# A change to a kernel

A Trainium2 kernel in raw Bass for eight cores. Each change is traced through the code before it is run; then its result is given, and at the end why.

## The inputs

From the reference program:

~~~python
kernel_name = 'mk_seq_postln_d1_jaxref_1024_44a54b'
def setup_inputs(seed: int = 0):
    np.random.seed(seed)
    _w = jnp.asarray
    def _L0_attn_setup():
        import jax, jax.numpy as jnp
        import numpy as np
        import math
        B, T, D = (4, 2048, 1024)
        H = 16
        HD = D // H
        LAT = 128
        ROPE = 32
        EPS = 1e-06
        def rms_norm(x, g):
            rms = jnp.sqrt(jnp.mean(x * x, axis=-1, keepdims=True) + EPS)
            return g * (x / rms)
        key = jax.random.key(seed)
        ks = jax.random.split(key, 7)
        s = lambda fan_in: 1.0 / math.sqrt(fan_in)
        x = jax.random.normal(ks[0], (B, T, D), dtype=jnp.float32)
        Wq = jax.random.normal(ks[1], (D, D), dtype=jnp.float32) * s(D)
        Wkv = jax.random.normal(ks[2], (D, LAT), dtype=jnp.float32) * s(D)
        Wk = jax.random.normal(ks[3], (LAT, H * ROPE), dtype=jnp.float32) * s(LAT)
        Wv = jax.random.normal(ks[4], (LAT, H * (HD - ROPE)), dtype=jnp.float32) * s(LAT)
        Wo = jax.random.normal(ks[5], (D, D), dtype=jnp.float32) * s(D)
        q_g = jnp.ones((HD,), dtype=jnp.float32)
        k_g = jnp.ones((ROPE,), dtype=jnp.float32)
        return {'x': x, 'Wq': Wq, 'Wkv': Wkv, 'Wk': Wk, 'Wv': Wv, 'Wo': Wo, 'q_g': q_g, 'k_g': k_g}
    _L0_attn_in = _L0_attn_setup()
    def _L0_ffn_setup():
        import jax, jax.numpy as jnp
        import numpy as np
        HIDDEN = 1024
        INNER = 4096
        def _weight_quant(w):
            scale = 1.0 / jnp.clip(jnp.mean(jnp.abs(w)), 1e-05)
            wq = jnp.clip(jnp.round(w * scale), -1.0, 1.0) / scale
            return w + jax.lax.stop_gradient(wq - w)
        def _act_quant(x):
            scale = 127.0 / jnp.clip(jnp.max(jnp.abs(x), axis=-1, keepdims=True), 1e-05)
            xq = jnp.clip(jnp.round(x * scale), -128.0, 127.0) / scale
            return x + jax.lax.stop_gradient(xq - x)
        def _bitlinear(x, w):
            return jnp.einsum('bsi,oi->bso', _act_quant(x), _weight_quant(w))
        key = jax.random.key(seed)
        k0, k1, k2, k3 = jax.random.split(key, 4)
        x = jax.random.normal(k0, (4, 2048, HIDDEN), dtype=jnp.float32)
        w_gate = jax.random.normal(k1, (INNER, HIDDEN), dtype=jnp.float32) / np.sqrt(HIDDEN)
        w_up = jax.random.normal(k2, (INNER, HIDDEN), dtype=jnp.float32) / np.sqrt(HIDDEN)
        w_down = jax.random.normal(k3, (HIDDEN, INNER), dtype=jnp.float32) / np.sqrt(INNER)
        return {'x': x, 'w_gate': w_gate, 'w_up': w_up, 'w_down': w_down}
    _L0_ffn_in = _L0_ffn_setup()
    _d = {
        "L0_attn_x": _L0_attn_in["x"],
        "L0_attn_Wq": _L0_attn_in["Wq"],
        "L0_attn_Wkv": _L0_attn_in["Wkv"],
        "L0_attn_Wk": _L0_attn_in["Wk"],
        "L0_attn_Wv": _L0_attn_in["Wv"],
        "L0_attn_Wo": _L0_attn_in["Wo"],
        "L0_attn_q_g": _L0_attn_in["q_g"],
        "L0_attn_k_g": _L0_attn_in["k_g"],
        "L0_ffn_w_gate": _L0_ffn_in["w_gate"],
        "L0_ffn_w_up": _L0_ffn_in["w_up"],
        "L0_ffn_w_down": _L0_ffn_in["w_down"],
    }
    _x0 = _d["L0_attn_x"]
    _d["L0_attn_x"] = jax.random.normal(jax.random.fold_in(jax.random.key(seed), 1), (4, 4096, 1024), dtype=_x0.dtype)
    del _x0
    return _d
~~~

## The kernel

This version passes the check below. Parts that the changes do not touch are left out, as marked.

~~~python
import numpy as np
import concourse.bass as bass
import concourse.mybir as mybir
from contextlib import ExitStack
from concourse.bass_utils import run_bass_kernel_spmd
F32 = mybir.dt.float32
BF16 = mybir.dt.bfloat16
FP8 = mybir.dt.float8e4
I8 = mybir.dt.int8
AF = mybir.ActivationFunctionType
ALU = mybir.AluOpType
AX = mybir.AxisListType.X
# ... lines 13 to 15 left out
OWN = 2048
INNER = 4096
# ... lines 18 to 26 stand in the diff
W_UP = [s for io in range(8) for s in (io, 8 + io)]
W_DOWN = [16 + s for s in range(8)]
class Group:
    def __init__(self, bank, before, late):
        self.done = 0
        self.bank = bank
        self.before = before
        self.out = before + 1
        self.late = late
# ... lines 36 to 39 left out
        self.late = set()
# ... lines 41 to 59 left out
        self.stored = [0, 0]
# ... lines 61 to 63 left out
class Plan:
# ... lines 65 to 69 left out
        self.wready = {}
        self.build()
    def add(self, kind, **of):
        self.steps.append((kind, of))
# ... lines 74 to 76 left out
    def build(self):
        add, ring, count = self.add, self.ring, self.count
        order = []
# ... lines 80 to 89 left out
        slot_of = {}
        landed, used = [0] * 11, [0] * 11
# ... lines 92 to 98 stand in the diff
            kind, a, j = it
            if k >= 9:
# ... lines 101 to 121 left out
        def item_due(lead=2.0):
            if st["item"] >= len(order):
                return False
            it = order[st["item"]]
# ... lines 126 to 132 stand in the diff
                g = ring.take()
                add("mean", a=st["mean"], g=g)
                self.finish(g)
                ring.give(g)
                st["mean"] = None
            it = order[st["item"]]
            st["item"] += 1
            kind, a, b = it
            prefetch()
            k, m = slot_of[it if kind != "keep" else ("sum", a, b)]
            used[k] += 1
            eng = "ACT" if kind == "sum" and b % 2 and st["acts"] else "DVE"
            if eng == "DVE":
                st["dve"] = max(st["dve"], st["now"]) + (2.3 if kind == "sum" else 2.8)
            if kind == "sum":
                add("sum", a=a, b=b, k=k, m=m, eng=eng, abs=st["abs"])
                if eng == "ACT":
                    st["abs"] = (k, used[k])
                else:
                    st["dsum"] = (k, used[k])
                if b == 15:
# ... lines 154 to 172 stand in the diff
                lend.add(k)
                slots.append(k)
            prefetch()
        def withdraw(ks):
            for k in ks:
                lend.discard(k)
                if k in slots:
                    slots.remove(k)
# ... lines 181 to 189 left out
        def use(b):
# ... lines 191 to 217 left out
        old = None
        for p in range(16):
# ... lines 220 to 254 left out
            old = q
# ... lines 256 to 276 left out
        wo_pend = []
# ... lines 278 to 286 left out
        def wo_ln1(ti):
            def project(fh):
                g = ring.take()
                add("wo", ti=ti, fh=fh, g=g)
                self.finish(g)
                ring.give(g)
                self.wo_out[2 * ti + fh] = g
# ... lines 294 to 312 stand in the diff
                if of["gi"] == 0:
# ... lines 314 to 332 stand in the diff
                        if old and not ffn_on[0]:
                            add("den", **old)
                        add("score", pair=1, **of)
                        add("exp", **of)
                        if old and ffn_on[0]:
                            add("den", **old)
                        if old:
                            after_den(old)
                        pend.append(of)
                        n += 1
                        n_step[0] = n
# ... lines 344 to 357 stand in the diff
                ring.late.add(b)
            att_over[0] = True
            while wo_pend:
                wo_step(1)
# ... lines 362 to 380 stand in the diff
                k = wslot(n)
                while wlist[n] not in self.wready:
                    stream_step()
                add("wload", slab=wlist[n], k=k, read=w_read[k], first=w_landed[k] == 0,
                    used=tuple(used))
                w_landed[k] += 1
                w_of[n] = (k, w_landed[k])
                nwl[0] += 1
# ... lines 389 to 400 left out
        def up(u, hs, tiles, between=(), early=None):
# ... lines 402 to 406 left out
            for at, (io, i) in enumerate(order_up):
                if io not in pairs:
# ... lines 409 to 414 left out
                    if io >= 4:
                        try_prologue(u + 1)
# ... lines 417 to 423 stand in the diff
                    g = ring.take()
                    for part in range(2):
                        add("up", u=u, i=i, part=part, w=kk[w], g=g)
                        if early and (at == 14 and (w or part) or at == 15):
# ... lines 428 to 433 stand in the diff
                    if w == 0:
                        k = n_u[0] % 2
# ... lines 436 to 444 left out
                def rest(k=k, g=gs[1], g0=gs[0], i=i, io=io):
                    half = io // 2 - 2
                    stored = hs.stored[half] if hs.index < 2 and i == 1 and io >= 4 else 0
# ... lines 448 to 460 left out
        def tile_parts(u, hs, i):
# ... lines 462 to 470 left out
            def stored(q):
# ... lines 472 to 478 left out
            def first():
# ... lines 480 to 486 left out
        def quant_parts(u, hs, tiles, by_tile=False):
# ... lines 488 to 503 left out
            order = [(q, i) for i in tiles for q in range(4)] if by_tile else [
# ... lines 505 to 509 left out
        def down(u, hs, tiles, out, between=()):
# ... lines 511 to 513 left out
            for fh in range(2):
                acc = {i: ring.take() for i in tiles}
                for kk in range(4):
# ... lines 517 to 522 left out
                    if fh == 0 and kk == 3:
                        for i in tiles:
                            hs.loads[i] += 1
                            add("x1load", u=u, i=i, hs=hs.index, read=hs.read[1],
                                stored=hs.stored[i])
# ... lines 528 to 548 left out
            def store(i, n):
# ... lines 550 to 555 left out
        def ffn():
            add("swgu")
            setA, setB = HSet(0), HSet(1)
            u = 0
# ... lines 560 to 571 stand in the diff
                u += 1
            wlist[nw[0] + 16:] = (W_UP + W_DOWN) * (7 - u) + W_DOWN
            before = None
            for v in range(u, 8):
                hs = (setA, setB)[(v - u) % 2]
# ... lines 577 to 584 stand in the diff
                if before is not None:
                    between, out = quant_parts(before[0], before[1], (0, 1))
                yield from up(v, hs, (0, 1), between)
# ... lines 588 to 596 left out
        ffn_on = [False]
        ffn_it = None
        credit = 0.0
        xo_on = False
        for part in attention():
# ... lines 602 to 614 stand in the diff
                ffn_it = ffn()
                ffn_on[0] = True
            if ffn_it is not None:
# ... lines 618 to 626 left out
class Waits:
# ... lines 628 to 630 left out
    def wait_ge(self, sem, value):
        if value > self.passed.get(id(sem), 0):
            self.passed[id(sem)] = value
            self.engine.wait_ge(sem, value)
def build_nc():
# ... lines 636 to 646 left out
    dhf = nc.dram_tensor("hflag", [128, 1], F32, kind="ExternalInput").ap()
# ... lines 648 to 651 left out
    P = Plan()
    steps = P.steps
    es = ExitStack()
    with es:
        sem = lambda n: es.enter_context(nc.semaphore(n))
# ... lines 657 to 667 stand in the diff
        wabs = sb("wabs", [128, 48], F32)
        xsA = sb("xsA", [128, 16], F32)
        xsT = sb("xsT", [128, 16], F32)
        xsC = sb("xsC", [128, 16], F32)
# ... lines 672 to 675 left out
        qb = sb("qb", [128, 2048], F32)
        pvb = sb("pvb", [128, 512], F32)[:]
# ... lines 678 to 681 left out
        PSr = ps_sc.rearrange("p (j n) -> p j n", j=4)
# ... lines 683 to 686 left out
        S = sb("S", [128, 8192], F32)
# ... lines 688 to 692 left out
        wbuf4 = [rv(10240 + 1024 * k, 1024) for k in range(NW)]
# ... lines 694 to 709 left out
        woef = S[:, 2048:4096].bitcast(BF16)
        r_t = [S[:, 4096:5120], sb("r_t1", [128, D], F32)[:]]
        n_t = S[:, 5120:6144]
# ... lines 713 to 718 stand in the diff
        ab = lambda name, shape, dt: att.enter_context(nc.sbuf_tensor(name, shape, dt))
# ... lines 720 to 723 left out
        PT = [PTs[:, 2048 * k:2048 * k + 2048] for k in range(NPT)]
        fw.append(PTs[:, 0:4096].bitcast(F32))
        PTr = [p.rearrange("p (j n) -> p j n", j=4) for p in PT]
# ... lines 727 to 732 stand in the diff
        hqT = [[hAE, hA[0][:, 0:2048].bitcast(BF16)], [hBE, hB[0][:, 0:2048].bitcast(BF16)], h1T]
        x1 = [[h[1][:, 2048 + 1024 * i:3072 + 1024 * i] for i in range(2)] for h in (hA, hB)]
        x1.append(x1one)
        s_small, s_wp, s_wo = sem("small_in"), sem("wproj_in"), sem("wo_in")
        s_const, s_gq = sem("constants"), sem("gq_negM")
        s_ld = [sem(f"stream_in{k}") for k in range(11)]
        s_used = [sem(f"stream_used{k}") for k in range(11)]
        s_x = [sem(f"x_in{k}") for k in range(4)]
        s_wq = [sem(f"wq_in{k}") for k in range(4)]
        s_wst, s_fi = sem("weight_stats"), sem("quantized")
        s_fqo = [sem(f"quant_out{k}") for k in range(3)]
        s_wk = sem("work_group")
        s_free = [sem(f"bank_empty{b}") for b in range(8)]
# ... lines 746 to 752 stand in the diff
        s_xo = [sem("xo_in0"), sem("xo_in1")]
        s_x1 = [sem("x1_out0"), sem("x1_out1")]
# ... lines 755 to 761 stand in the diff
        s_dn = sem("down_block")
        s_x1l = [[sem(f"x1_in{a}{i}") for i in range(2)] for a in range(3)]
        s_y = sem("normed2")
        s_Y = [[sem(f"y_out{a}{i}") for i in range(2)] for a in range(3)]
        def tensor_program(pe):
            w = Waits(pe)
            def empty(g):
                if g.late and g.bank < 4:
                    w.wait_ge(s_exp, 640)
                elif g.late:
                    w.wait_ge((s_den, s_pvc)[g.bank - 4], 16)
                elif not g.before:
                    w.wait_ge(s_pair["p3"], P.pair_uses[3])
                w.wait_ge(s_free[g.bank], g.before)
            for kind, o in steps:
# ... lines 777 to 786 left out
                elif kind == "qmm":
                    g, c5, gi = o["g"], o["c5"], o["gi"]
# ... lines 789 to 834 left out
                elif kind == "mean":
                    g, a = o["g"], o["a"]
                    w.wait_ge(s_const, 5)
# ... lines 838 to 841 left out
                elif kind == "score":
                    n, tc, gi, sc, stc = o["n"], o["tc"], o["gi"], o["sc"], o["stc"]
                    if n == 0:
# ... lines 845 to 851 stand in the diff
                        mm = pe.matmul(
                            ps_sc[:, j * 512 + stc:j * 512 + 512],
# ... lines 854 to 857 left out
                    mm.then_inc(s_sc, 1)
                elif kind == "den":
                    n, sc, stc = o["n"], o["sc"], o["stc"]
# ... lines 861 to 867 stand in the diff
                                  stop=(sc == o["smax"] - 1), skip_group_check=True,
                                  tile_position=(0, 32 * j))
                elif kind == "pv":
                    n, gi, sc, stc = o["n"], o["gi"], o["sc"], o["stc"]
                    if sc == 0:
                        w.wait_ge(s_pvc, 4 * o["tc"] + gi)
                    j0 = sc // 2
                    vt = (2 * (j0 // 4) + sc % 2) * 4 + j0 % 4
                    for j in range(4):
                        h = vt * 512 + (4 * gi + j) * 32
                        mm = pe.matmul(ps_pv[32 * j:32 * j + 32, stc:512], vtok[:, h:h + 32],
                                       PT[n % NPT][:, j * 512 + stc:j * 512 + 512],
                                       start=(sc == 0), stop=(sc == o["smax"] - 1),
                                       skip_group_check=True, tile_position=(0, 32 * j))
                    mm.then_inc(s_pv, 1)
# ... lines 883 to 889 stand in the diff
                        mm = pe.matmul(bank[g.bank], outcT[:, a:a + 128],
# ... lines 891 to 893 left out
                elif kind == "up":
                    g, u, i = o["g"], o["u"], o["i"]
                    k, m = o["w"]
                    if o["part"] == 0:
                        w.wait_ge(s_xqT[i], 16 * (u + 1))
                        w.wait_ge(s_wf[k], 16 * m)
# ... lines 900 to 924 left out
        def scalar_program(act):
            w = Waits(act)
            n_th = 0
            for kind, o in steps:
# ... lines 929 to 933 left out
                elif kind == "lnexpk":
# ... lines 935 to 941 left out
                    act.activation(rsb[0], rsb[0], AF.Exp, scale=-0.5).then_inc(s_rsk, 1)
                elif kind == "lnexpq":
# ... lines 944 to 950 left out
                    act.activation(rsb[1], rsb[1], AF.Exp, scale=-0.5).then_inc(s_rsq, 1)
                elif kind == "sum" and o["eng"] == "ACT":
                    k, n = o["k"], 16 * o["a"] + o["b"]
                    w.wait_ge(s_ld[k], 16 * o["m"])
                    w.wait_ge(s_wk, P.proj_done)
                    if o["abs"]:
                        w.wait_ge(s_used[o["abs"][0]], o["abs"][1])
                    act.activation(junk, fw[k], AF.Abs,
# ... lines 959 to 980 stand in the diff
                    w.wait_ge(s_xs, o["u"] + 1)
                    w.wait_ge(s_wk, P.proj_done)
                    w.wait_ge(s_used[P.abs[0]], P.abs[1])
# ... lines 984 to 989 left out
        def vector_program(dve):
            w = Waits(dve)
            n_vec = 0
            n_agg = n_am = 0
            s_of, agg_of = {}, {}
            w.wait_ge(s_small, 48)
            dve.scalar_tensor_tensor(gq, gcol[:, 0:1], 0.125, gcol[:, 1:2],
                                     ALU.mult, ALU.mult).then_inc(s_gq, 1)
            dve.tensor_mul(grow[:, 0:32], grow[:, 0:32], grow[:, 32:64]).then_inc(s_gq, 1)
            w.wait_ge(s_gq, 2)
            dve.tensor_reduce(negM, grow[:, 0:32], AX, ALU.max,
                              apply_absolute_value=True).then_inc(s_gq, 1)
# ... lines 1002 to 1007 stand in the diff
                    w.wait_ge(s_ld[k], 16 * o["m"])
                    dve.tensor_reduce(wabs[:, n:n + 1], fw[k], AX, ALU.add,
                                      apply_absolute_value=True).then_inc(s_used[k], 1)
                elif kind == "wsum":
                    a = o["a"]
                    if o["abs"]:
                        w.wait_ge(s_used[o["abs"][0]], o["abs"][1])
                    w.wait_ge(s_used[o["dsum"][0]], o["dsum"][1])
                    dve.tensor_reduce(wsum[:, a:a + 1], wabs[:, 16 * a:16 * a + 16], AX,
                                      ALU.add).then_inc(s_wst, 1)
                elif kind == "mean":
                    g, a = o["g"], o["a"]
                    w.wait_ge(s_wk, g.done)
                    dve.tensor_scalar(swb[:, a:a + 1], bank[g.bank][:, 0:1],
                                      1.0 / float(INNER * D), 1e-5, ALU.mult,
# ... lines 1023 to 1035 stand in the diff
                                      saturate=False).then_inc(s_fi, 1)
                elif kind == "kvout":
# ... lines 1038 to 1051 left out
                elif kind == "qout":
                    g, a = o["g"], (o["c5"] // 2) * 2048 + o["gi"] * 512
                    w.wait_ge(s_rsq, o["n"] + 1)
                    dve.scalar_tensor_tensor(qn[:, a:a + 512], wide[g.bank][:, 0:512], gq[:, 0:1],
# ... lines 1056 to 1077 stand in the diff
                    w.wait_ge(s_wk, g.done)
                    w.wait_ge(s_xo[ti % 2], 16 * (ti // 2 + 1))
                    dve.tensor_add(half, bank[g.bank], half).then_inc(s_free[g.bank], 1)
                elif kind == "stats1":
                    ti = o["ti"]
                    rt = r_t[ti % 2]
                    for hh in range(2):
                        g = P.wo_out[2 * ti + hh]
                        w.wait_ge(s_free[g.bank], g.out)
                        dve.bn_stats(st6[:, 6 * hh:6 * hh + 6],
                                     rt[:, hh * 512:hh * 512 + 512]).then_inc(s_vec, 1)
                        n_vec += 1
                    w.wait_ge(s_vec, n_vec)
# ... lines 1091 to 1093 left out
                elif kind == "norm1":
# ... lines 1095 to 1097 left out
                    dve.tensor_scalar(rt, rt, mv[:, 0:1], mv[:, 2:3], ALU.subtract,
                                      ALU.mult).then_inc(s_n1, 1)
# ... lines 1100 to 1204 left out
                elif kind == "evict":
                    g, u, i, a = o["g"], o["u"], o["i"], o["hs"]
                    half = x1[a][i][:, o["fh"] * 512:o["fh"] * 512 + 512]
# ... lines 1208 to 1213 left out
                elif kind == "norm2":
# ... lines 1215 to 1228 left out
                    for i in o["tiles"]:
                        p = 1 + i
                        w.wait_ge(s_pw, agg_of[16 + i])
                        dve.tensor_scalar(xx[i], xx[i], mv[:, 4 * p:4 * p + 1],
                                          mv[:, 4 * p + 2:4 * p + 3], ALU.subtract,
                                          ALU.mult).then_inc(s_y, 1)
        def gpsimd_program(pool):
# ... lines 1236 to 1241 left out
            for gi in range(4):
                if gi == 2:
                    pool.dma_start(out=xt[1], in_=dx[1]).then_inc(s_x[1], 16)
                pool.dma_start(out=wq[:, 2048 * gi:2048 * gi + 2048],
                               in_=dwq[gi]).then_inc(s_wq[gi], 16)
            pool.memset(mhalf, -0.5)
            pool.memset(epsc, 1e-6).then_inc(s_const, 1)
            pool.memset(ones32[:], 1.0)
            pool.memset(tri[:], 1.0).then_inc(s_const, 1)
            w.wait_ge(s_const, 2)
            pool.affine_select(tri[:], tri[:], [[1, 128]], ALU.is_ge, 0.0, base=0,
# ... lines 1253 to 1261 stand in the diff
                                   channel_multiplier=1).then_inc(s_bd, 1)
                w.wait_ge(s_bd, 2 * j + 1)
                done = pool.affine_select(at, at, [[0, 32]], ALU.is_ge, 0.0, base=32 * j + 31,
                                          channel_multiplier=-1)
                done.then_inc(s_const if j == 3 else s_bd, 1)
                if j < 3:
                    w.wait_ge(s_bd, 2 * j + 2)
# ... lines 1269 to 1274 left out
            for kind, o in steps:
# ... lines 1276 to 1279 left out
                elif kind == "woload":
                    w.wait_ge(s_rsk, 16)
                    w.wait_ge(s_rsq, 16)
                    for b, p in enumerate(wide):
                        w.wait_ge(s_pair[p], P.pair_uses[b])
# ... lines 1285 to 1302 stand in the diff
                    factor(0)
                elif kind == "norm2":
# ... lines 1305 to 1308 left out
                elif kind == "qround":
# ... lines 1310 to 1312 left out
                    w.wait_ge(s_used[7], P.used[7])
                    w.wait_ge(s_wk, P.proj_done)
# ... lines 1315 to 1320 left out
        def sync_program(sp):
            w = Waits(sp)
            sp.dma_start(out=gcol, in_=dgc).then_inc(s_small, 16)
            sp.dma_start(out=grow, in_=dgr).then_inc(s_small, 16)
            sp.dma_start(out=hflag, in_=dhf).then_inc(s_small, 16)
            stored = [[0, 0], [0, 0], [0, 0]]
            def load_xo(ti):
                sp.dma_start(out=r_t[ti % 2],
                             in_=dxo[ti * 128:ti * 128 + 128, :]).then_inc(s_xo[ti % 2], 16)
            for kind, o in steps:
                if kind == "load":
# ... lines 1332 to 1334 left out
                    w.wait_ge(s_used[k], o["used"])
                    w.wait_ge(s_wk, o["ready"])
                    sp.dma_start(out=fw[k], in_=src).then_inc(s_ld[k], 16)
                elif kind == "qstore":
                    a, b, n = o["a"], o["b"], o["n"]
                    w.wait_ge(s_fi, n + 1)
                    sp.dma_start(out=sW[8 * a + b // 2, :, (b % 2) * 512:(b % 2) * 512 + 512],
                                 in_=fq4[n % 3]).then_inc(s_fqo[n % 3], 16)
                elif kind == "xofirst":
                    w.wait_ge(s_used[8], P.used[8])
                    load_xo(0)
                    load_xo(1)
                elif kind == "store1":
                    ti = o["ti"]
                    w.wait_ge(s_n1, ti + 1)
                    sp.dma_start(out=sx1[ti * 128:ti * 128 + 128, :],
                                 in_=r_t[ti % 2]).then_inc(s_x1[ti % 2], 16)
# ... lines 1352 to 1360 stand in the diff
                    w.wait_ge(s_wk, P.proj_done)
                    w.wait_ge(s_wk, o["read"])
# ... lines 1363 to 1368 left out
                elif kind == "wload":
                    k, slab = o["k"], o["slab"]
# ... lines 1371 to 1376 stand in the diff
                        w.wait_ge(s_fqo[q], 16 * P.wready[slab][q])
                    w.wait_ge(s_wk, o["read"][0])
                    w.wait_ge(s_dn, o["read"][1])
                    sp.dma_start(out=wbuf4[k], in_=sW[slab]).then_inc(s_wf[k], 16)
                elif kind == "qpart":
# ... lines 1382 to 1384 left out
                    if o["fresh"] and a == 0:
                        w.wait_ge(s_used[4], P.used[4])
                        w.wait_ge(s_wk, P.proj_done)
# ... lines 1388 to 1392 left out
                elif kind == "x1load":
# ... lines 1394 to 1396 left out
                    w.wait_ge(s_x1[i], 16 * (u + 1))
                    sp.dma_start(out=x1[a][i],
                                 in_=sx1[ti * 128:ti * 128 + 128, :]).then_inc(s_x1l[a][i], 16)
                elif kind == "ystore":
# ... lines 1401 to 1403 left out
                                 in_=x1[a][i]).then_inc(s_Y[a][i], 16)
                    stored[a][i] += 1
# ... lines 1406 to 1412 stand in the diff
            blk.scalar(scalar_program)
            blk.gpsimd(gpsimd_program)
# ... lines 1415 to 1466 left out
~~~

## The check

Each version is built for the chip and then run in the instruction-level simulator with its race detector on. The run must end, and the outputs must be finite and agree with the reference within bounds. A version can fail by a data race, a semaphore race, a deadlock, NaN or inf, wrong values, a read of memory that it has not written, or a refusal by the build. The simulator fills memory that was never written with NaN and refuses most reads of bytes that still belong to an earlier tile. The race detector takes semaphore waits and drains, with what follows from them, as order. Queue order serves between TensorE's matmuls and transposes, except in the row-tile case below; on another engine it does not order a compute instruction's write after an earlier compute instruction's read, whatever the distance. It also counts as data races, when nothing orders them, two engines on one PSUM bank and 32-partition quadrant, reads included; two matmuls from different row tiles of one tiling mode into one bank and quadrant; and two Pool instructions in which different Q7 cores both read or both write the same 16 partitions, the cores being counted from each operand's start partition. A wait on an engine's compute instruction covers its earlier compute instructions. Most reads of SBUF or PSUM bytes last written under another tensor's name are refused, padding included.

## Change 1, to the kernel above

~~~diff
--- before.py
+++ after.py
@@ -18,9 +18,9 @@
 NPT = 3
 LAG = 2
 NW = 4
+QW = 2
 KEEP = (5, 7, 4)
 RATE = 8.0
-GAP = 24
 T_LOAD = (3.5, 6.0, 4.8)
 EARLY = 3
 QMM = ([(0, c) for c in range(4)], [(0, c) for c in range(4, 8)] + [(1, c) for c in range(8)])
@@ -92,7 +92,7 @@
         self.used = used
         stored = [0, 0, 0]
         st = {"on": False, "load": 0, "item": 0, "q": 0, "mean": None, "now": 0.0, "dma": 0.0,
-              "dve": 0.0, "acts": False, "proj": True, "abs": None, "ffn": 2}
+              "dve": 0.0, "acts": False, "proj": True, "abs": None, "ffn": 2, "half": []}
         due = {}
         ready = [0] * 11
         def may_hold(k, it):
@@ -126,7 +126,14 @@
             if it[0] == "keep":
                 return st["dve"] <= st["now"] + lead
             return it in due and due[it] <= st["now"] + lead and st["dve"] <= st["now"] + lead
-        def stream_step():
+        def stream_half():
+            if st["half"]:
+                st["half"].pop()()
+            elif st["item"] < len(order):
+                stream_step(True)
+        def stream_step(split=False):
+            if st["half"]:
+                st["half"].pop()()
             if st["item"] >= len(order):
                 return
             if st["mean"] is not None and not st["proj"]:
@@ -154,19 +161,26 @@
                     add("wsum", a=a, abs=st["abs"], dsum=st["dsum"])
                     st["mean"] = a
             else:
-                o = st["q"] % 3
-                add("quant", a=a, k=k, m=m, n=st["q"], o=o, stored=stored[o], use=used[k])
-                stored[o] += 1
+                n = st["q"]
+                add("qscale", a=a, k=k, m=m, n=n)
                 st["q"] += 1
             if (kind != "sum" or b < 16 - KEEP[a]) and k in lend:
                 slots.append(k)
             prefetch()
             if kind in ("keep", "quant"):
-                add("qstore", a=a, b=b, n=st["q"] - 1)
-                slab = 8 * a + b // 2
-                if slab in half:
-                    self.wready[slab] = tuple(stored)
-                half.add(slab)
+                def clip(use=used[k]):
+                    o = n % 3
+                    add("quant", k=k, n=n, o=o, stored=stored[o], use=use)
+                    stored[o] += 1
+                    add("qstore", a=a, b=b, n=n)
+                    slab = 8 * a + b // 2
+                    if slab in half:
+                        self.wready[slab] = tuple(stored)
+                    half.add(slab)
+                if split:
+                    st["half"].append(clip)
+                else:
+                    clip()
         half = set()
         def lend_slots(ks):
             for k in ks:
@@ -294,19 +308,26 @@
             def store():
                 add("store1", ti=ti)
                 ln_done[0] = ti + 1
-            return [lambda: project(0), lambda: project(1), lambda: add("stats1", ti=ti), None,
-                    lambda: add("norm1", ti=ti), lambda: add("quant1", ti=ti), None, store]
+            def next_xo():
+                if 0 < ti < 15:
+                    add("xoload", ti=ti + 1)
+            return [lambda: project(0), None, lambda: project(1), lambda: add("stats1", ti=ti),
+                    lambda: (add("norm1", ti=ti), next_xo()), lambda: add("quant1", ti=ti),
+                    None, store]
         def wo_step(n):
             while wo_pend and n:
                 n -= 1
                 w = wo_pend.pop(0)
                 if w:
                     w()
+        def wo_turn(left):
+            if not ffn_on[0] or not in_up[0] or len(wo_pend) >= 2 * left - 4:
+                wo_step(2)
+        in_up = [False]
         recips = []
         def recip():
             if recips:
-                g16, half = recips.pop(0)
-                add("recip", g16=g16, half=half)
+                add("recip", g16=recips.pop(0))
         def after_den(of):
             add("pv", **of)
             if of["sc"] == of["smax"] - 1:
@@ -314,19 +335,25 @@
                     wo_step(1000)
                 g16 = 4 * of["tc"] + of["gi"]
                 add("chain", g16=g16)
-                recips.extend([(g16, 0), (g16, 1)])
+                recips.append(g16)
         def attention():
             pend = []
-            n = masks = 0
+            n = last = 0
+            masks = [0, 0]
             for tc in range(4):
                 for gi in range(4):
                     smax = 8 * tc + 8
                     for sc in range(smax):
                         stc = 128 * (sc // 2 - 4 * tc) if sc >= 8 * tc else 0
-                        if sc >= 8 * tc:
-                            masks += 1
+                        edge = 0 if sc < 8 * tc else 1 + sc % 2
+                        masks[int(ffn_on[0])] += edge == 1
                         of = {"n": n, "tc": tc, "gi": gi, "sc": sc, "smax": smax, "stc": stc,
-                              "masks": masks if sc >= 8 * tc else 0}
+                              "edge": edge, "masks": masks[:] if edge == 1 else [0, 0],
+                              "late": int(ffn_on[0]),
+                              "split": last == 2}
+                        last = edge
+                        if pend and pend[-1]["edge"] == 1 and pend[-1]["late"]:
+                            add("mask", **pend[-1])
                         old = pend.pop(0) if len(pend) == LAG else None
                         chain_next[0] = sc == LAG - 2 or sc == LAG - 3 + smax
                         add("score", pair=0, **of)
@@ -344,14 +371,13 @@
                         if sc >= LAG:
                             recip()
                         if gi or sc >= LAG + 3:
-                            wo_step(2)
+                            wo_turn(smax + LAG - sc if gi == 0 else 0)
                         yield 1
                 for ti in range(4 * tc, 4 * tc + 4):
                     wo_pend.extend(wo_ln1(ti))
             for of in pend:
                 add("den", **of)
                 after_den(of)
-            recip()
             recip()
             for b in range(6):
                 ring.ids.append(b)
@@ -362,19 +388,21 @@
                 yield 1
         wlist = (W_UP + W_DOWN + W_DOWN) * 8
         nwl, nw = [0], [0]
-        more = {"first": None, "order": []}
-        w_read, w_landed = [(0, 0)] * (NW + 8), [0] * (NW + 8)
+        more = {"first": 0, "order": list(range(NW))}
+        w_read, w_landed = [(0, 0)] * (NW + QW + 8), [0] * (NW + QW + 8)
         w_of = {}
         tg_free, hq_n = [None, None], [0, 0]
         xqT_read = [0, 0]
         fetched, factored, n_u, n_q = set(), set(), [0], [0]
         blocks, normed, n_r = [0], [0], [0]
         def wslot(n):
-            if more["first"] is None or n < more["first"]:
-                return n % NW
             return more["order"][(n - more["first"]) % len(more["order"])]
+        def more_w(new):
+            n, old = nwl[0], more["order"]
+            more["order"] = new + [wslot(n + k) for k in range(len(old))]
+            more["first"] = n
         def ahead():
-            return len(more["order"]) or NW
+            return len(more["order"])
         def load_w(upto):
             while nwl[0] < min(upto, len(wlist)):
                 n = nwl[0]
@@ -417,7 +445,7 @@
                     pairs[io] = [w_of[nw[0]], w_of[nw[0] + 1]]
                     nw[0] += 2
                 elif io == 7 and early is not None:
-                    load_w(nw[0] + 2)
+                    load_w(nw[0] + ahead() - 2)
                 kk = pairs[io]
                 gs = []
                 for w in range(2):
@@ -428,6 +456,8 @@
                             early.pop(0)()
                         if part == 0:
                             flush()
+                            if u == 0 and at:
+                                stream_half()
                             yield 4
                     self.finish(g)
                     gs.append(g)
@@ -560,12 +590,16 @@
             while 320 - n_step[0] > 32:
                 while not try_prologue(u):
                     yield None
+                if u == 1:
+                    more_w(list(range(NW, NW + QW)))
                 first, out = tile_parts(u, setA, 0)
-                yield from up(u, setA, (0, 1), (), first)
+                in_up[0] = True
+                yield from up(u, setA, (0, 1), (), first if u else [])
+                in_up[0] = False
+                while st["item"] < len(order) or st["half"]:
+                    stream_step()
                 while first:
                     first.pop(0)()
-                while st["item"] < len(order):
-                    stream_step()
                 second, out2 = tile_parts(u, setA, 1)
                 yield from down(u, setA, (0,), out, second)
                 yield from down(u, setA, (1,), out2)
@@ -577,8 +611,7 @@
                 if v == u + 1:
                     while not att_over[0]:
                         yield None
-                    more["first"], more["order"] = nwl[0], list(range(NW, NW + 8)) + [
-                        (nwl[0] + k) % NW for k in range(NW)]
+                    more_w(list(range(NW + QW, NW + QW + 8)))
                 while not try_prologue(v):
                     yield None
                 between = []
@@ -602,13 +635,12 @@
             st["now"] += 2.75 if ffn_on[0] else 2.25
             if ffn_it is None and not chain_next[0] and st["item"] < n_ffn and item_due():
                 stream_step()
-            elif ffn_it is not None and item_due():
-                stream_step()
             if st["item"] >= n_kept and not xo_on:
                 xo_on = True
                 add("xofirst")
             if st["item"] >= n_ffn and ln_done[0] >= 2 and ffn_it is None:
                 take_back((0, 2, 5, 6))
+                withdraw((1, 3))
                 st["acts"] = False
                 self.abs = st["abs"]
                 st["ffn"] = 1
@@ -657,11 +689,12 @@
         sb = lambda name, shape, dt: es.enter_context(nc.sbuf_tensor(name, shape, dt))
         psb = lambda name, shape, dt: es.enter_context(nc.psum_tensor(name, shape, dt))
         tri = sb("tri", [128, 128], BF16)
-        seen = sb("seen", [128, 32], BF16)
         cst = sb("cst", [128, 128], F32)
         bd32, onesf = cst[:, 0:64].bitcast(BF16), cst[:]
         col = sb("col", [128, 24], F32)
         mhalf, epsc, hflag, gq, negM, swgu = [col[:, k:k + 1] for k in range(6)]
+        hidM = col[:, 21:22]
+        rc = sb("rc", [128, 16], F32)[:]
         gcol, wsum, swb, wscl, sm = [col[:, a:b] for a, b in (
             (6, 8), (8, 11), (11, 14), (14, 17), (17, 21))]
         ones32 = sb("ones32", [128, 32], BF16)
@@ -713,6 +746,8 @@
         xq_t = S[:, 6144:6656].bitcast(BF16)
         outcT = S[:, 6656:7680].bitcast(BF16)
         dsb = S[:, 7680:8192]
+        dT = S[:, 5120:5632]
+        dTc = dT.rearrange("p (b r) -> p b r", r=32)
         sq = [S[:, 512 * k:512 * k + 512].bitcast(BF16) for k in range(4)]
         rsb = [S[:, 2048:3072], S[:, 3072:3584]]
         att = ExitStack()
@@ -727,6 +762,7 @@
         att.close()
         hB = [sb("hB0", [128, 4096], F32)[:], sb("hB1", [128, 4096], F32)[:]]
         hBE = sb("hBE", [128, 4096], BF16)[:]
+        wbuf4 += [qb[:, 1024 * k:1024 * k + 1024] for k in range(QW)]
         wbuf4 += [sb(f"wb{k}", [128, 1024], F32)[:] for k in range(8)]
         wbuf = [w.bitcast(FP8) for w in wbuf4]
         hset = [hA, hB, [hA[0], hA[0]]]
@@ -746,7 +782,9 @@
         s_pair = {p: sem(f"pair_empty_{p}") for p in wide}
         s_sq, s_ln, s_rsk, s_rsq = sem("squares"), sem("lnq"), sem("inv_rms_k"), sem("inv_rms_q")
         s_sc, s_exp, s_mask, s_pv = sem("scores"), sem("exps"), sem("masks"), sem("pv")
+        s_lmask = sem("late_masks")
         s_den, s_pvc, s_outc = sem("den_copied"), sem("pv_copied"), sem("outc")
+        s_dT = sem("den_transposed")
         s_vec = sem("vector_step")
         s_agg, s_add, s_pw = sem("norm_stats"), sem("norm_eps"), sem("norm_factor")
         s_n1, s_q1 = sem("normed1"), sem("quantized1")
@@ -755,7 +793,7 @@
         s_xq = sem("xq_out")
         s_xqT = [sem("xqT_in0"), sem("xqT_in1")]
         s_xs = sem("x_scales")
-        s_wf = [sem(f"slab_in{k}") for k in range(NW + 8)]
+        s_wf = [sem(f"slab_in{k}") for k in range(NW + QW + 8)]
         s_th, s_r = sem("tanh"), sem("h_scales")
         s_hm, s_hq = sem("h_rounded"), sem("h_quantized")
         s_hT = [sem("hqT_in0"), sem("hqT_in1")]
@@ -845,7 +883,7 @@
                         for b, p in enumerate(wide):
                             w.wait_ge(s_pair[p], P.pair_uses[b])
                     else:
-                        w.wait_ge(s_exp, 2 * n - 1 + o["pair"])
+                        w.wait_ge(s_exp, 2 * n if o["split"] else 2 * n - 1 + o["pair"])
                     j0 = sc // 2
                     kc = ((2 * (j0 // 4) + sc % 2) * 4 + gi) * 512 + (j0 % 4) * 128
                     for j in (2 * o["pair"], 2 * o["pair"] + 1):
@@ -861,7 +899,8 @@
                     if sc == 0:
                         w.wait_ge(s_den, 4 * o["tc"] + o["gi"])
                     w.wait_ge(s_exp, 2 * n + 2)
-                    w.wait_ge(s_mask, o["masks"])
+                    w.wait_ge(s_mask, o["masks"][0])
+                    w.wait_ge(s_lmask, o["masks"][1])
                     for j in range(4):
                         pe.matmul(ps_den[32 * j:32 * j + 32, stc:512], ones32[:],
                                   PT[n % NPT][:, j * 512 + stc:j * 512 + 512], start=(sc == 0),
@@ -883,7 +922,7 @@
                 elif kind == "wo":
                     g, ti, fh = o["g"], o["ti"], o["fh"]
                     w.wait_ge(s_wo, 16)
-                    w.wait_ge(s_outc, 8 * (ti // 4) + 8)
+                    w.wait_ge(s_outc, 4 * (ti // 4) + 4)
                     empty(g)
                     for c in range(4):
                         a = c * 512 + (ti % 4) * 128
@@ -959,22 +998,33 @@
                                    accum_out=wabs[:, n:n + 1]).then_inc(s_used[k], 1)
                 elif kind == "exp":
                     n, stc = o["n"], o["stc"]
-                    w.wait_ge(s_gq, 4)
+                    w.wait_ge(s_gq, 6)
                     w.wait_ge(s_used[10], P.used[10])
                     w.wait_ge(s_pv, n - NPT + 1)
-                    for hf in range(2):
-                        w.wait_ge(s_sc, 2 * n + hf + 1)
-                        act.activation(PTr[n % NPT][:, 2 * hf:2 * hf + 2, stc:512],
-                                       PSr[:, 2 * hf:2 * hf + 2, stc:512], AF.Exp,
-                                       bias=negM[:, 0:1]).then_inc(s_exp, 1)
+                    if o["edge"] == 2:
+                        w.wait_ge(s_sc, 2 * n + 2)
+                        act.activation(PTr[n % NPT][:, :, stc:stc + 128],
+                                       PSr[:, :, stc:stc + 128], AF.Exp,
+                                       bias=hidM[:, 0:1]).then_inc(s_exp, 1 if stc < 384 else 2)
+                        if stc < 384:
+                            act.activation(PTr[n % NPT][:, :, stc + 128:512],
+                                           PSr[:, :, stc + 128:512], AF.Exp,
+                                           bias=negM[:, 0:1]).then_inc(s_exp, 1)
+                    else:
+                        for hf in range(2):
+                            w.wait_ge(s_sc, 2 * n + hf + 1)
+                            act.activation(PTr[n % NPT][:, 2 * hf:2 * hf + 2, stc:512],
+                                           PSr[:, 2 * hf:2 * hf + 2, stc:512], AF.Exp,
+                                           bias=negM[:, 0:1]).then_inc(s_exp, 1)
                 elif kind == "chain":
                     g16 = o["g16"]
                     tc = g16 // 4
                     w.wait_ge(s_pv, sum(4 * (8 * t + 8) for t in range(tc))
                               + (g16 % 4 + 1) * (8 * tc + 8))
-                    w.wait_ge(s_outc, 2 * g16)
+                    w.wait_ge(s_dT, g16)
                     w.wait_ge(s_used[9], P.used[9])
                     act.copy(dsb, ps_den).then_inc(s_den, 1)
+                    w.wait_ge(s_outc, g16)
                     act.copy(pvb, ps_pv).then_inc(s_pvc, 1)
                 elif kind == "tanh":
                     g, k, ti = o["g"], o["k"], o["ti"]
@@ -1002,6 +1052,9 @@
             w.wait_ge(s_gq, 3)
             dve.tensor_scalar_mul(negM, negM,
                                   -1.01 * 0.125 * 8.0 * float(np.sqrt(32.0))).then_inc(s_gq, 1)
+            dve.tensor_scalar(hidM, hflag, 1.0, 1e4, ALU.subtract, ALU.mult).then_inc(s_gq, 1)
+            w.wait_ge(s_gq, 5)
+            dve.tensor_add(hidM, hidM, negM).then_inc(s_gq, 1)
             for kind, o in steps:
                 if kind == "sum" and o["eng"] == "DVE":
                     k, n = o["k"], 16 * o["a"] + o["b"]
@@ -1023,13 +1076,15 @@
                                       ALU.max).then_inc(s_free[g.bank], 1)
                     w.wait_ge(s_free[g.bank], g.out)
                     dve.reciprocal(wscl[:, a:a + 1], swb[:, a:a + 1]).then_inc(s_wst, 1)
-                elif kind == "quant":
-                    k, a, n, q = o["k"], o["a"], o["n"], o["o"]
+                elif kind == "qscale":
+                    k, a, n = o["k"], o["a"], o["n"]
                     w.wait_ge(s_ld[k], 16 * o["m"])
                     w.wait_ge(s_wst, 2 * a + 2)
                     w.wait_ge(s_fi, n)
                     dve.tensor_scalar(fi, fw[k], wscl[:, a:a + 1], -1.0, ALU.mult,
                                       ALU.max).then_inc(s_used[k], 1)
+                elif kind == "quant":
+                    k, n, q = o["k"], o["n"], o["o"]
                     w.wait_ge(s_used[k], o["use"])
                     w.wait_ge(s_fqo[q], 16 * o["stored"])
                     dve.tensor_scalar(fq[q], fi, 1.0, None, ALU.min,
@@ -1056,22 +1111,33 @@
                                              rsb[1], ALU.mult,
                                              ALU.mult).then_inc(s_pair[g.bank], 1)
                 elif kind == "recip":
-                    g16, half = o["g16"], o["half"]
-                    tc = g16 // 4
-                    dh = dsb[:, 256 * half:256 * half + 256]
+                    g16 = o["g16"]
+                    tc, c = g16 // 4, (g16 % 4) * 512
                     w.wait_ge(s_den, g16 + 1)
-                    dve.tensor_scalar_max(dh, dh, 1e-30).then_inc(s_vec, 1)
+                    w.wait_ge(s_used[8], P.used[8])
+                    dve.transpose(dT, dsb).then_inc(s_dT, 1)
+                    w.wait_ge(s_dT, g16 + 1)
+                    dve.tensor_scalar_max(rc, dTc[:, :, 0], 1e-30).then_inc(s_vec, 1)
                     n_vec += 1
                     w.wait_ge(s_vec, n_vec)
-                    dve.reciprocal(dh, dh).then_inc(s_vec, 1)
+                    dve.reciprocal(rc, rc).then_inc(s_vec, 1)
+                    n_vec += 1
+                    w.wait_ge(s_vec, n_vec)
+                    dve.transpose(dTc, rc.rearrange("p (b r) -> p b r", r=1)
+                                  .broadcast_to((128, 16, 32))).then_inc(s_vec, 1)
                     n_vec += 1
                     w.wait_ge(s_vec, n_vec)
                     w.wait_ge(s_pvc, g16 + 1)
                     if tc:
                         w.wait_ge(s_wk, P.wo_out[8 * tc - 1].done)
-                    c = (g16 % 4) * 512 + 256 * half
-                    dve.tensor_mul(outcT[:, c:c + 256], pvb[:, 256 * half:256 * half + 256],
-                                   dh).then_inc(s_outc, 1)
+                    dve.tensor_mul(outcT[:, c:c + 512], pvb, dT).then_inc(s_outc, 1)
+                elif kind == "mask":
+                    n, stc = o["n"], o["stc"]
+                    at = PTr[n % NPT][:, :, stc:stc + 128]
+                    w.wait_ge(s_const, 4)
+                    w.wait_ge(s_exp, 2 * n + 2)
+                    dve.tensor_mul(at, at, tri.rearrange("p (r n) -> p r n", r=1)
+                                   .broadcast_to((128, 4, 128))).then_inc(s_lmask, 1)
                 elif kind == "wo":
                     g, ti, fh = o["g"], o["ti"], o["fh"]
                     half = r_t[ti % 2][:, fh * 512:fh * 512 + 512]
@@ -1253,9 +1319,6 @@
                                channel_multiplier=-1)
             pool.memset(bd32, 1.0).then_inc(s_const, 1)
             w.wait_ge(s_const, 3)
-            w.wait_ge(s_small, 48)
-            pool.tensor_scalar(seen[:], bd32[:, 0:32], hflag[:, 0:1], None, ALU.mult).then_inc(s_seen, 1)
-            w.wait_ge(s_seen, 1)
             for j in range(4):
                 at = bd32[:, 32 * j:32 * j + 32]
                 pool.affine_select(at, at, [[0, 32]], ALU.is_ge, 0.0, base=-32 * j,
@@ -1285,18 +1348,13 @@
                     w.wait_ge(s_wk, P.proj_done)
                     pool.memset(onesf, 1.0).then_inc(s_const, 1)
                     pool.dma_start(out=woef, in_=dwo).then_inc(s_wo, 16)
-                elif kind == "exp" and o["masks"]:
+                elif kind == "exp" and o["edge"] == 1 and not o["late"]:
                     n, stc = o["n"], o["stc"]
                     at = PTr[n % NPT][:, :, stc:stc + 128]
                     w.wait_ge(s_exp, 2 * n + 2)
-                    if o["sc"] % 2 == 0:
-                        pool.tensor_tensor(at, at, tri.rearrange("p (r n) -> p r n", r=1)
-                                           .broadcast_to((128, 4, 128)),
-                                           ALU.mult).then_inc(s_mask, 1)
-                    else:
-                        pool.tensor_tensor(at, at, seen[:, 0:1].rearrange("p (r n) -> p r n", r=1)
-                                           .broadcast_to((128, 4, 128)),
-                                           ALU.mult).then_inc(s_mask, 1)
+                    pool.tensor_tensor(at, at, tri.rearrange("p (r n) -> p r n", r=1)
+                                       .broadcast_to((128, 4, 128)),
+                                       ALU.mult).then_inc(s_mask, 1)
                 elif kind == "stats1":
                     n_agg += 1
                     w.wait_ge(s_agg, n_agg)
@@ -1352,9 +1410,10 @@
                     w.wait_ge(s_q1, ti + 1)
                     sp.dma_start(out=sxq[ti * 128:ti * 128 + 128, :],
                                  in_=xq_t).then_inc(s_xq, 16)
-                    if ti + 2 < 16:
-                        w.wait_ge(s_x1[ti % 2], 16 * (ti // 2 + 1))
-                        load_xo(ti + 2)
+                elif kind == "xoload":
+                    ti = o["ti"]
+                    w.wait_ge(s_x1[ti % 2], 16 * (ti // 2))
+                    load_xo(ti)
                 elif kind == "fetch":
                     u = o["u"]
                     w.wait_ge(s_xq, 16 * (2 * u + 2))
@@ -1371,6 +1430,10 @@
                     if o["first"] and k < NW:
                         w.wait_ge(s_wk, P.proj_done)
                         w.wait_ge(s_used[5 + k // 2], P.used[5 + k // 2])
+                    elif o["first"] and k < NW + QW:
+                        w.wait_ge(s_fi, 48)
+                        for q in range(3):
+                            w.wait_ge(s_fqo[q], 256)
                     elif o["first"]:
                         w.wait_ge(s_pv, 320)
                     for q in range(3):
@@ -1406,7 +1469,7 @@
             for a in range(3):
                 for i in range(2):
                     w.wait_ge(s_Y[a][i], 16 * stored[a][i])
-        s_bd, s_seen = sem("bd_steps"), sem("seen_mask")
+        s_bd = sem("bd_steps")
         with nc.Block() as blk:
             blk.tensor(tensor_program)
             blk.vector(vector_program)
~~~

### Trace

1. The diff in order.
   - Constants: QW=2 in, GAP out.
   - The quant step splits into "qscale" and a closure `clip`; `stream_half` can defer the second.
   - wo_ln1 is reordered and gains an "xoload" step; `wo_turn` paces it.
   - recip becomes one step per g16.
   - Attention gains edge, late, split and a DVE "mask" step. PE adds waits on s_lmask.
   - Slab slots: `more_w`, two slots on qb, s_wf enlarged.
   - `seen` goes; hidM = col[:,21:22], rc [128,16] and dT = S[:,5120:5632] come. s_seen goes; s_lmask and s_dT come.
   - The odd-edge exp uses bias hidM. The chain waits on s_dT, then s_outc.

2. hidM. On DVE s_gq counts gq 1, grow 2, negM reduce 3, negM scale 4, hidM 5, `tensor_add(hidM, hidM, negM)` 6. The add stands behind `wait_ge(s_gq, 5)`, which covers the scale too. hflag was waited for by `w.wait_ge(s_small, 48)` at the head. ACT waits for 6. Column 21 lies just past sm (17:21) in a 24-wide tensor. With hflag 1 the bias is negM; with 0 it is negM-1e4, whose exp is 0. That matches the old multiply by seen over the same 128 columns.

3. Exp counts. An odd edge with stc 0, 128 or 256 gives two increments of 1; stc 384 gives one of 2. Every n therefore ends at 2n+2, and the 640 in `empty` still holds. Could PE overwrite a bank being read? Each of the two activations reads all four banks, so score n+1 must wait for both. `"split": last == 2` makes both pairs wait for 2n, and the last sc of a group is odd, so the next group's first score is split too. The PSUM page's bank rule is kept. An increment of 2 on a compute instruction: the Trainium skill's overview says compute semaphores go by 1, yet it does not say a builder refuses 2, and no wait depends on the intermediate value.

4. Masks. `masks[int(ffn_on[0])] += edge == 1` and `late` are fixed in the same iteration, so s_mask counts Pool's and s_lmask DVE's exactly. mask(n) is added at the start of iteration n+1, after exp n and before den(n) at n+2. An even edge sc always has sc+1 after it in its group, so `pend[-1]` never misses one. Odd edges wait [0,0]: nothing edits their PT. DVE waits `s_const` 4; the bd32 memset (3) and the last select (4) follow tri's affine_select on Pool, so tri is covered. Rewriting PT[n%3] waits on pv(n-3), which follows the masked den. Closed.

5. recip values. dsb repeats each denominator over 32 rows. After the 32x32 block transpose, dTc[32j+r, b, 0] = den_j[32b+r]. rc holds 16 columns. The second transpose of rc broadcast over 32 gives dT[32j+r, 32b+c] = rc[32j+c, b] = 1/den_j[32b+c], the layout pvb has. All operands of the two transposes are SBUF, fp32, from partition 0. Each dependent DVE step has a wait: s_dT, then three s_vec. rc is written before it is read.

6. dsb and pvb. ACT rewrites dsb after `s_dT >= g16`, i.e. after transpose g16-1 has read it, and pvb after `s_outc >= g16`, i.e. after the multiply g16-1. PE waits on s_outc at 4*(ti//4)+4, one per g16. recip g16-1 is emitted at sc=2 of the following group, before chain g16, so ACT's new wait on s_outc closes no cycle. One final `recip()` serves the one left.

7. Is the write of dT ordered after the previous `tensor_mul` has read it? DVE queue order does not serve. s_den g16+1 does not directly follow s_outc g16. When late, mask steps come after that multiply on DVE; den waits on s_lmask, pv follows den, chain waits on s_pv, so s_den covers the multiply. When not late, the order rests on other DVE work: a qscale/quant pair between two recips supplies it, since quant waits on s_used of a qscale issued after the multiply. Whether each group receives one depends on the due times in lines left out. This stays open.

8. dT lies on n_t (5120:6144). quant1 of the next ti stands behind stats1, which waits on s_free of DVE adds issued after an earlier multiply, so that direction closes. The other: quant1 of the last ti, then recip. With paced turns, left=4 (sc=smax-2) pops norm1 and quant1, and mask(smax-2) comes one iteration later, so s_den covers it. If leftovers come in bulk by `wo_step(1000)`, the cover would have to come from other DVE steps.

9. `w.wait_ge(s_used[8], P.used[8])` in recip: if slot 8's final use followed recip 0 on DVE, DVE would wait for itself. xofirst waits for the same count once `st["item"] >= n_kept`; slot 8's last item is set in omitted lines. Slots 9 and 10 are already needed finished by the chain and the first exp. Open, with no printed line showing a later use.

10. Split quant. fi is rewritten by qscale n only after s_fi n, and quant reads it after s_used. `stream_step` pops a pending half first, so the order of n holds; the closure's n, a, b, k are per call. `wready` is set inside clip, and `while wlist[n] not in self.wready` calls stream_step, which drains the half. The u=0 loop runs until items and halves are empty before down.

11. qb as slab slots. First use waits for s_fi 48 and all s_fqo at 256: 48 quants over three buffers make 16 stores of 16. more_w adds these at u==1, after all quants are emitted, so SP does not block work behind it. The rotation starts at nwl with new slots first, then the old in sequence. `load_w(nw[0] + ahead() - 2)` leaves the last pair's two slots alone: 6 slots, 4 ahead.

12. xoload. For ti=2 it waits s_x1[0] >= 16; store1(0) was emitted earlier, and SP waited s_q1 for 0 in store1, so quant1 has read r_t. ti=15 is loaded from norm1(14); xofirst loads 0 and 1. None is skipped. Removing s_seen takes its only printed waits too; Pool's bd32 loop still follows s_const 3.

13. Weighing. No printed line yields a certain fault. Riskiest is dT written over the previous multiply's read or quant1's read (race), then slot 8's final count (deadlock). For late groups the line that closes dT is `w.wait_ge(s_lmask, o["masks"][1])`, through s_pv and s_den; early groups lean on the quant pairs. The forecast is a pass, with a data race as the main alternative.

Verdict before the run: it passes the check (chance of passing: 62 in 100).

### Result

The version passed the check.

## Why change 1 passed

A near version deadlocked:

~~~text
DeadlockException: Deadlock detected!
simulate(): machine quiescent with 5 timeline(s) still parked — deadlock:
  Core 0: DVE waits for PL, PL waits for DVE.
  Core 0: DVE is stuck at I-9815 (EventSemaphore, just before kernel.py:1269): h_rounded (Sem196) is 0 and must be >= 1. PL I-14135 (TensorScalarPtr, kernel.py:1376) would add 1, but comes 1 instruction after I-14134, where PL is stuck; 127 more instructions would add to it.
  Core 0: PL is stuck at I-14134 (EventSemaphore, just before kernel.py:1376): stream_used7 (Sem123) is 14 and must be >= 15. DVE I-9883 (TensorScalarPtr, kernel.py:1084) would add 1, but comes 68 instructions after I-9815, where DVE is stuck.
[cut]
~~~

From that version to this one:

~~~diff
--- before.py
+++ after.py
@@ -595,10 +595,10 @@
                 first, out = tile_parts(u, setA, 0)
                 in_up[0] = True
-                yield from up(u, setA, (0, 1), (), first)
+                yield from up(u, setA, (0, 1), (), first if u else [])
                 in_up[0] = False
+                while st["item"] < len(order) or st["half"]:
+                    stream_step()
                 while first:
                     first.pop(0)()
-                while st["item"] < len(order) or st["half"]:
-                    stream_step()
                 second, out2 = tile_parts(u, setA, 1)
                 yield from down(u, setA, (0,), out, second)
~~~

The place that could most easily have broken is the order of the steps at the end of the first `up`, where `first` holds the tile's steps for `u == 0`. Pool's "qround" branch waits `w.wait_ge(s_used[7], P.used[7])`, the final count of slot 7, and DVE's "qscale" raises that count. So every "qscale" on slot 7 must be emitted before the DVE step that waits for Pool's rounding.

The passing version hands `up` an empty list through `first if u else []`. It then runs `while st["item"] < len(order) or st["half"]: stream_step()` and only afterwards pops `first`.

The near version gave `first` to `up`, which pops it through `early` at `at == 14` and 15, and it drained the stream last. Its message shows the cycle. DVE I-9815 wants h_rounded at 1. Pool I-14135 would add that, but Pool is stuck at I-14134 with stream_used7 at 14 of 15. The missing add is DVE I-9883, 68 instructions after I-9815. It is a "qscale": counted from the hunk header `@@ -1023,13 +1076,15 @@`, line 1084 is `dve.tensor_scalar(fi, fw[k], wscl[:, a:a + 1], -1.0, ALU.mult,`, and the diff between the two versions adds as many lines as it removes above it.

The rule comes from the code and the message: an engine's queue issues in order, so a wait cannot be met by a later instruction of the same engine. What kept the same call safe in the original kernel rests on lines left out.

On a chip. No chip run of this version is shown, and a pass in the simulator leaves that open.

The trace in hindsight. The forecast was right. The pass was carried by steps 2 to 6 and 10 to 12, which closed the mask, exp, recip, qb and xoload orders. The nearest fault was not weighed: step 10 notes that the loop empties items and halves "before down", but not that it also stands before `first` is popped, and slot 7 with Pool's "qround" wait is never traced. Step 13 named slot 8 as the deadlock risk instead. The simulator run settles the open doubts of steps 7, 8 and 9: no race on dT was reported and slot 8's count was reached. Steps 7 to 9 rested on due times, quant1 and slot lines left out.

To carry over. When steps are moved between a generator's early hooks and a drain loop, list each wait on a final count such as `P.used[k]` and check that every step raising it is emitted before anything, on the raising engine, that depends on the waiter.
